# A change to a kernel

A Trainium2 kernel in raw Bass. Each change is traced through the code before it is run; then its result is given, and at the end why.

## The inputs

The reference program's inputs, by name, type and shape:

~~~text
x: float32 [32, 32, 512]
condB_thresholds: float32 [32]
condB_deltas: float32 [32]
condB_zeropoints: float32 [32]
itok_B_0_23: int32 [32]
L0_attn_in_proj_w: float32 [18560, 512]
L0_attn_conv_w: float32 [10240, 1, 4]
L0_attn_conv_b: float32 [10240]
L0_attn_dt_bias: float32 [128]
L0_attn_A_log: float32 [128]
L0_attn_D: float32 [128]
L0_attn_norm_w: float32 [8192]
L0_attn_out_w: float32 [512, 8192]
L0_cond2_W: float32 [512, 512]
L0_cond2_b: float32 [512]
L0_cond2_lora_As: float32 [32, 512, 16]
L0_cond2_lora_Bs: float32 [32, 16, 512]
L0_ffn_c1_w: float32 [16, 512]
L0_ffn_c2_w: float32 [1792, 16]
L0_ffn_w1: float32 [1792, 512]
L0_ffn_w2t: float32 [1792, 512]
~~~

## The kernel

This version passes the check below. Parts that the changes do not touch are left out, as marked.

~~~python
from contextlib import ExitStack
import concourse.bass as bass
from concourse import mybir
F32 = mybir.dt.float32
BF16 = mybir.dt.bfloat16
I32 = mybir.dt.int32
F32R = mybir.dt.float32r
ALU = mybir.AluOpType
ACT = mybir.ActivationFunctionType
AX = mybir.AxisListType
P = 128
B, L, HID = 32, 32, 512
TOK = B * L
TILES = TOK // P
HALF = TOK // 2
HT = TILES // 2
NB = P // L
K = HID // P
H, HP, NST, GROUPS, CK = 128, 64, 128, 8, 4
# ... lines 20 to 22 left out
SLOTS = CTILES // GROUPS
HEADS = 2
EPS = 1e-5
LEVELS = 32
NTH = 32
STEPS = NTH - 1
# ... lines 29 to 42 stand in the diff
BC_PAR = 2 * HID
WBC = 2 * HID + 2 * (CK + 1)
RING = 4
AHEAD = 2
PAIRS = SLOTS // 2
# ... lines 48 to 54 stand in the diff
        def sem(name):
            return ctx.enter_context(nc.semaphore(name))
        def wait(eng, s, value):
            if not isinstance(value, int) or value > 0:
                eng.wait_ge(s, value)
        ident = sb("ident", [P, P])
        neg_ident = sb("neg_ident", [P, P])
        ident16 = sb("ident16", [P, P], BF16)
        same_seq = sb("same_seq", [P, P])
        upto = sb("upto", [P, P])
        above = sb("above", [P, P])
        eye_pos = sb("eye_pos", [P, L])
        future = sb("future", [P, L])
# ... lines 68 to 74 stand in the diff
        xl = sb("xl", [P, K, TOK], F32R)
# ... lines 76 to 92 stand in the diff
        tmin = mx("tmin", [P, 1])
        twork = mx("twork", [P, 2, NTH])
        wdt = mx("wdt", [P, K * H])
        wdh, wdl = mx("wdh", [P, K * H], F32R), mx("wdl", [P, K * H], F32R)
        bias_dt = mx("bias_dt", [P, H])
        exp_a = mx("exp_a", [P, H])
# ... lines 99 to 130 left out
        w1h, w1l = sb("w1h", [P, K, FF], F32R), sb("w1l", [P, K, FF], F32R)
        eq = sb("eq", [P, NCH, FC // BLK, BLK], BF16)
        bmax, best = sb("bmax", [P, FC // BLK]), sb("best", [P, FC // BLK])
        c2s = sb("c2s", [RANK, FF])
# ... lines 135 to 146 stand in the diff
        hsel = sb("hsel", [P, NCH, FC])
        hth, htl = sb("hth", [P, FT, P], F32R), sb("htl", [P, FT, P], F32R)
        ps = {n: ctx.enter_context(nc.psum_tensor("ps_" + n, [P, 512], F32))
              for n in ("X", "G", "T", "Y", "O0", "O1", "O2", "O3")}
        pX, pG, pT, pY = ps["X"], ps["G"], ps["T"], ps["Y"]
        pO = [ps[f"O{j}"] for j in range(HT)]
        tab_in, x_in, x_again, acc_in, dt_in = sem("tab_in"), sem("x_in"), sem("x_again"), sem("acc_in"), sem("dt_in")
        const_ones, const_sel, const_done, const_dve = (
            sem("const_ones"), sem("const_sel"), sem("const_done"), sem("const_dve"))
        absx_done, sorted_done, mask_done, mask_free, mask_used, cell_done = (
            sem("absx_done"), sem("sorted_done"), sem("mask_done"), sem("mask_free"), sem("mask_used"), sem("cell_done"))
        dve_chain, act_chain = sem("dve_chain"), sem("act_chain")
        q_done, xh_done, xl_done = sem("q_done"), sem("xh_done"), sem("xl_done")
        dtp_done, dtz_done, act_dt, cum_mm, dts_done, cum_done = (
            sem("dtp_done"), sem("dtz_done"), sem("act_dt"), sem("cum_mm"), sem("dts_done"), sem("cum_done"))
        wdh_done, wdl_done = sem("wdh_done"), sem("wdl_done")
        raw_in = [sem(f"raw_in{i}") for i in range(2)]
        wo_in = [sem(f"wo_in{i}") for i in range(RING)]
        bd_in = sem("bd_in")
        wbc_in = sem("wbc_in")
        wh_done, wl_done, woh_done, wol_done, wbh_done, wbl_done = (
            sem("wh_done"), sem("wl_done"), sem("woh_done"), sem("wol_done"), sem("wbh_done"), sem("wbl_done"))
        bc_proj, x_proj, g_proj = sem("bc_proj"), sem("x_proj"), sem("g_proj")
        t_done, y_done, d_done, o_done = sem("t_done"), sem("y_done"), sem("d_done"), sem("o_done")
        cb_mm, v_done = sem("cb_mm"), sem("v_done")
        xt_done, xs_done, gate_done, gh_done = sem("xt_done"), sem("xs_done"), sem("gate_done"), sem("gh_done")
        gsq_done, exp_done, bc_act, tap_done = sem("gsq_done"), sem("exp_done"), sem("bc_act"), sem("tap_done")
        conv_step, conv_done = sem("conv_step"), sem("conv_done")
        bc_tap, bc_step, bc_conv = sem("bc_tap"), sem("bc_step"), sem("bc_conv")
        grp_done, m1_done, ddt_done, sco_done = sem("grp_done"), sem("m1_done"), sem("ddt_done"), sem("sco_done")
# ... lines 177 to 187 stand in the diff
            sem("f_hl"), sem("f_o"), sem("f_out"), sem("f_st"))
        block = ctx.enter_context(nc.Block())
        def run_groups(eng, body):
            body(0, 0)
            with eng.Fori(1, GROUPS - 1) as g:
# ... lines 193 to 198 left out
        def weights_at_rest(eng):
            for r in range(AHEAD):
                eng.wait_ge(raw_in[r], 16 * (2 * CTILES // 2 + 1))
                eng.wait_ge(wo_in[r], 16 * (2 * CTILES // RING + 1))
            eng.wait_ge(wbc_in, 16 * (2 * GROUPS + 1))
        def is_at(g, value):
            return isinstance(g, int) and g == value
        def seqs(ap):
            return ap.rearrange("p (b t) -> p b t", t=L)
# ... lines 208 to 213 left out
        def _(sp):
            for i, t in enumerate((th, deltas, zps)):
                sp.dma_start(tabs[:, i, 0:NTH], t.partition_broadcast(P)).then_inc(tab_in, 16)
            xi = masks[1].rearrange("p (k t) -> p k t", k=K)
            sp.dma_start(xi, x_cols[:, :, 0:HALF]).then_inc(x_in, 16)
            sp.dma_start(wdt[:, :], w_dt).then_inc(dt_in, 16)
            sp.dma_start(bias_dt[:, :], dt_bias.partition_broadcast(P)).then_inc(dt_in, 16)
            sp.dma_start(exp_a[:, :], a_log.partition_broadcast(P)).then_inc(dt_in, 16)
            sp.dma_start(wbc[:, :], w_bc[0]).then_inc(wbc_in, 16)
            for n in range(AHEAD):
# ... lines 224 to 231 stand in the diff
                if half == 2:
                    return
                d = g - half * GROUPS
                for s in range(SLOTS):
# ... lines 236 to 246 left out
                    if is_at(g, 0) and s == 2:
                        sp.wait_ge(xl_done, 1)
                        sp.dma_start(xi, x_cols[:, :, HALF:TOK]).then_inc(x_in, 16)
                    if finish and s == 0:
                        sp.wait_ge(mask_used, STEPS)
                        sp.dma_start(xi, x_cols[:, :, HALF:TOK]).then_inc(x_again, 16)
# ... lines 253 to 258 stand in the diff
                        for q in range(NB):
                            rows = slice(q * L, (q + 1) * L)
                            sp.dma_start(bd[rows, q, :], sco[rows, :]).then_inc(bd_in, 16)
            run_groups(sp, group)
# ... lines 263 to 270 stand in the diff
                if i >= 2:
                    sp.wait_ge(sl_done, i - 1)
                src = w1[:, i, :] if i < K else w2v[:, i - K, :]
                sp.dma_start(stage[:, i % 2, :], src).then_inc(stage_in[i % 2], 16)
            with sp.Fori(0, TILES) as t:
                sp.wait_ge(f_out, t + 1)
                sp.dma_start(out[t], acc[:, t, :]).then_inc(f_st, 16)
            sp.wait_ge(f_st, 16 * TILES)
        @block.gpsimd
# ... lines 280 to 288 stand in the diff
            def select(dst, src, op, fill, base, pattern, cm, step):
                if step:
                    pool.wait_ge(const_sel, step)
                nc.gpsimd.affine_select(out=dst, in_=src, compare_op=op, fill=fill, base=base,
                                        pattern=pattern, channel_multiplier=cm).then_inc(const_sel, 1)
            o_, s_, u_, a_, i_ = [t[:, :].rearrange("p (q i) -> p q i", q=NB)
                                  for t in (ones, same_seq, upto, above, ident)]
            select(s_, o_, ALU.is_ge, 0.0, 0, [[-L, NB], [0, L]], 1, 0)
            select(s_, s_, ALU.is_ge, 0.0, L - 1, [[L, NB], [0, L]], -1, 1)
# ... lines 298 to 303 stand in the diff
            nc.gpsimd.memset(bd[:, :, :], 0.0).then_inc(const_done, 1)
            def root(g):
                pool.wait_ge(var_read, g)
                nc.gpsimd.tensor_tensor(r4[:, :], v4[:, :], half_neg[:, :], ALU.pow).then_inc(r_done, 1)
            def group(g, half, quant=False, finish=False):
                for s in range(SLOTS if half < 2 else 1):
                    n = g * SLOTS + s
                    if s % 2 == 0 and half < 2:
# ... lines 312 to 315 left out
                        nc.gpsimd.tensor_tensor(
# ... lines 317 to 319 left out
                            ALU.mult).then_inc(m1_done, 1)
# ... lines 321 to 325 left out
                    src = gsq[:, :]
                    if s == 1:
                        wait(pool, v_done, g)
                        nc.gpsimd.tensor_tensor(gacc[:, :], src, ones[:, 0:1].broadcast_to([P, HALF]),
                                                ALU.mult).then_inc(gacc_done, 1)
                    else:
                        pool.wait_ge(gacc_done, n - 1)
# ... lines 333 to 338 stand in the diff
            def three(dst, terms, start=True, stop=True):
                for i, (sh, sl, mh, ml) in enumerate(terms):
                    pe.matmul(dst, sh, mh, start=(start and i == 0), stop=False)
                    pe.matmul(dst, sh, ml, start=False, stop=False)
                    mm = pe.matmul(dst, sl, mh, start=False, stop=(stop and i == len(terms) - 1))
                return mm
            def project(dst, hi, lo, half):
                tok = slice(half * HALF, (half + 1) * HALF)
                return three(dst[:, :], [(hi[:, k * P:(k + 1) * P], lo[:, k * P:(k + 1) * P],
                                          xh[:, k, tok], xl[:, k, tok]) for k in range(K)])
            def dt_projection(half):
                pe.wait_ge(wdl_done, 1)
                for j in range(HT):
                    at = (half * HT + j) * P
                    mm = three(pT[:, j * H:(j + 1) * H],
                               [(xh[:, k, at:at + P], xl[:, k, at:at + P], wdh[:, k * H:(k + 1) * H],
                                 wdl[:, k * H:(k + 1) * H]) for k in range(K)])
                mm.then_inc(dtp_done, 1)
            def running_sums(half):
                pe.wait_ge(dts_done, half + 1)
                pe.wait_ge(const_sel, 5)
                for j in range(HT):
                    mm = pe.matmul(pT[:, j * H:(j + 1) * H], upto[:, :], m1[:, :, :, :].rearrange(
                        "p j e i -> p (j e i)")[:, j * H:(j + 1) * H], start=True, stop=True)
                mm.then_inc(cum_mm, 1)
            def group(g, half, quant=False, finish=False):
                first = is_at(g, 0)
# ... lines 366 to 368 left out
                for s in range(SLOTS if half < 2 else 2):
# ... lines 370 to 396 left out
                    def turn_x():
                        pe.wait_ge(xs_done, n)
                        pe.wait_ge(exp_done, g * PAIRS + (s - 1) // 2 + 1 if s else g * PAIRS)
                        for j in range(HT):
                            mm = pe.transpose(pT[:, j * P:(j + 1) * P], xs[:, b1, j * P:(j + 1) * P], ident[:, :])
                        mm.then_inc(t_done, 1)
                    def y_products():
# ... lines 404 to 410 left out
                        for j in range(HT):
                            for e in range(HEADS):
                                at = (j * PH + e0 + e) * L
                                mm = pe.matmul(pY[e * HP:(e + 1) * HP, j * P:(j + 1) * P],
# ... lines 415 to 417 left out
                    def decay_sums():
# ... lines 419 to 421 left out
                        for j in range(HT):
                            dst = pT[:, j * PH * L:(j + 1) * PH * L]
# ... lines 424 to 428 left out
                            mm = pe.matmul(dst, ident16[:, :],
# ... lines 430 to 432 left out
                    def out_products():
# ... lines 434 to 438 left out
                        for j in range(HT):
                            at = slice(j * P, (j + 1) * P)
                            mm = three(pO[j][:, :], [(gh[:, b0, at], gl[:, b0, at], woh[:, b0, :], wol[:, b0, :])],
                                       start=(c == 0), stop=(c == SLOTS - 1))
                        mm.then_inc(o_done, 1)
                    def score_products():
                        pe.wait_ge(bc_act, 2 * (g + 1))
                        wait(pe, y2_done, SLOTS * g)
                        for j in range(HT):
                            mm = pe.matmul(pY[:, j * P:(j + 1) * P], bct[:, 0, j * P:(j + 1) * P],
                                           bct[:, 1, j * P:(j + 1) * P], start=True, stop=True)
                        mm.then_inc(cb_mm, 1)
                    def square_sums():
# ... lines 452 to 454 left out
                        for j in range(HT):
                            mm = pe.matmul(pG[:, j:j + 1], gacc[:, j * P:(j + 1) * P], ones[:, 0:1],
# ... lines 457 to 484 left out
                    else:
# ... lines 486 to 492 left out
                            out_products()
                        if own:
                            y_products()
                        if s == 1 and not first:
# ... lines 497 to 540 stand in the diff
                for i, bank in enumerate((pX, pG)):
                    at = slice(c * FC + i * FW, c * FC + (i + 1) * FW)
                    mm = pe.matmul(bank[:, 0:FW], vt[:, :], c2s[:, at], start=True, stop=True)
                mm.then_inc(f_i, 1)
            def neurons(n, c):
                wait(pe, f_sel, n)
                for i, bank in enumerate((pT, pY)):
                    at = slice(c * FC + i * FW, c * FC + (i + 1) * FW)
                    mm = three(bank[:, 0:FW], [(uh[:, k, :], ul[:, k, :], w1h[:, k, at], w1l[:, k, at])
                                               for k in range(K)])
                mm.then_inc(f_h, 1)
            def turn_h(n, c):
                pe.wait_ge(f_sel, n + 1)
                wait(pe, f_hl, n)
                for m in range(FT):
                    bank = (pO[1], pO[2])[m // 4]
                    mm = pe.transpose(bank[:, (m % 4) * P:(m % 4 + 1) * P], hsel[:, c, m * P:(m + 1) * P],
                                      ident[:, :])
                mm.then_inc(f_tr, 1)
            def ffn_out(n, c, t):
# ... lines 561 to 563 left out
                mm = three(pO[3][:, :], [(hth[:, m, :], htl[:, m, :], w2h[:, c * FT + m, :], w2l[:, c * FT + m, :])
# ... lines 565 to 594 left out
        def _(act):
            act.wait_ge(sorted_done, 1)
            act.wait_ge(x_in, 16)
            nc.scalar.activation(absx, masks[1], ACT.Abs).then_inc(absx_done, 1)
            act.wait_ge(absx_done, 1)
            def mask(step, b):
                act.wait_ge(mask_free, step + 1)
                nc.scalar.activation(masks[b], absx, ACT.Relu,
                                     bias=tneg[:, bass.ds(step + 1, 1)]).then_inc(mask_done, 1)
# ... lines 604 to 607 left out
            def high_part(dst, src):
                return nc.scalar.activation(dst, src, ACT.Copy)
            act.wait_ge(dt_in, 48)
            high_part(wdh[:, :], wdt[:, :]).then_inc(wdh_done, 1)
            act.wait_ge(wbc_in, 16)
            high_part(wbh[:, :], wbc[:, 0:2 * HID]).then_inc(wbh_done, 1)
# ... lines 614 to 619 stand in the diff
            def dt_functions(half):
                act.wait_ge(dtz_done, 2 * half + 1)
                nc.scalar.activation(ef, zf, ACT.Abs).then_inc(act_dt, 1)
                act.wait_ge(act_dt, 3 * half + 2)
# ... lines 624 to 626 left out
            def group(g, half, quant=False, finish=False):
                first = is_at(g, 0)
                for s in range(SLOTS if half < 2 else 1):
# ... lines 630 to 633 left out
                    def take_turned_x():
                        act.wait_ge(t_done, n)
                        nc.scalar.copy(xt[:, b1, :, :].rearrange("p j c -> p (j c)"), pT[:, :]).then_inc(xt_done, 1)
# ... lines 637 to 642 left out
                    if s == 0:
                        def bc_first_tap(i):
                            act.wait_ge(bc_proj, 2 * g + 1 + i)
                            wait(act, xs_done, SLOTS * g)
                            at = BC_PAR + i * (CK + 1) + CK - 1
# ... lines 648 to 653 left out
                        if own:
                            bc_first_tap(1)
                            for i in range(2):
                                act.wait_ge(bc_conv, 2 * g + 1 + i)
                                bias = wbc[:, BC_PAR + i * (CK + 1) + CK:BC_PAR + (i + 1) * (CK + 1)]
# ... lines 659 to 676 left out
                    if own and s == SLOTS - 1:
                        act.wait_ge(wbc_in, 16 * (g + 2))
                        high_part(wbh[:, :], wbc[:, 0:2 * HID]).then_inc(wbh_done, 1)
                    if own:
                        act.wait_ge(conv_done, n + 1)
                        nc.scalar.activation(xs[:, b0, :], xc[:, b0, :], ACT.Silu,
                                             bias=wo[:, s % RING, P_CB:P_CB + 1]).then_inc(xs_done, 1)
# ... lines 684 to 686 left out
                        nc.scalar.activation(gate[:, b0, :], pG[:, :], ACT.Silu).then_inc(gate_done, 1)
                    if own and s % 2 == 0:
                        act.wait_ge(d_done, g * PAIRS + s // 2 + 1)
                        nc.scalar.activation(dec[:, :, :, :].rearrange("p j e i -> p (j e i)"),
                                             pT[:, :], ACT.Exp).then_inc(exp_done, 1)
# ... lines 692 to 697 left out
                    if first and s == 4:
                        act.wait_ge(x_in, 32)
                        nc.scalar.activation(absx, masks[1], ACT.Abs).then_inc(absx_done, 1)
                    if lag1:
                        act.wait_ge(g_done, n)
                        nc.scalar.activation(gh[:, b1, :], gg[:, b1, :], ACT.Copy).then_inc(gh_done, 1)
# ... lines 704 to 739 stand in the diff
            def tile_input(t):
                wait(act, f_h, NCH * t)
                at = bass.ds(t * P, P)
                nc.scalar.activation(uh[:, :, :], xh[:, :, at].bitcast(F32), ACT.Copy)
                nc.scalar.activation(ul[:, :, :], xl[:, :, at].bitcast(F32), ACT.Copy).then_inc(f_ut, 1)
            def turned_high(count):
                act.wait_ge(f_tr, count)
                dst = hth[:, :, :].rearrange("p m c -> p (m c)")
                high_part(dst[:, 0:4 * P], pO[1][:, :])
                high_part(dst[:, 4 * P:FT * P], pO[2][:, 0:(FT - 4) * P]).then_inc(f_hh, 1)
# ... lines 750 to 755 stand in the diff
                router_input(t + 1)
                turned_high(NCH * t)
                turned_high(NCH * t + 1)
                tile_input(t + 1)
            for n in range(NCH * (TILES - 1), NCH * TILES + 1):
                turned_high(n)
        @block.vector
        def _(dve):
            chain = [0]
            def link(ins):
                chain[0] += 1
                ins.then_inc(dve_chain, 1)
                dve.wait_ge(dve_chain, chain[0])
            def low_part(dst, src, hi):
                return nc.vector.tensor_tensor(dst, src, hi.bitcast(F32), ALU.subtract)
# ... lines 771 to 787 left out
            def select(values, part, b, mask):
                return nc.vector.copy_predicated(values, mask.bitcast(I32), cell[:, b, part:part + 1].broadcast_to([P, QN]))
            start_selection()
            nc.vector.tensor_copy(cell[:, 0, :], tabs[:, 1:3, 1]).then_inc(mask_free, 2)
            def front_step(step, b):
# ... lines 793 to 798 left out
                select(zsel, 1, b, masks[b]).then_inc(mask_free, 1)
# ... lines 800 to 817 left out
            low_part(wdl[:, :], wdt[:, :], wdh[:, :]).then_inc(wdl_done, 1)
            dve.wait_ge(wbh_done, 1)
            low_part(wbl[:, :], wbc[:, 0:2 * HID], wbh[:, :]).then_inc(wbl_done, 1)
            dve.wait_ge(wh_done, 1)
            low_part(wl_[:, 0, :], wraw[:, 0, :], wh[:, 0, :]).then_inc(wl_done, 1)
            dve.wait_ge(x_again, 16)
            quantise(masks[0], masks[1], absx, dsel, zsel).then_inc(q_done, 8)
# ... lines 825 to 830 stand in the diff
            link(nc.vector.tensor_reduce(future[:, :], above[:, :].rearrange("p (q i) -> p i q", q=NB), AX.X, ALU.add))
            nc.vector.tensor_scalar(future16[:, :], future[:, :], MASKED, None, ALU.mult).then_inc(const_dve, 2)
            dve.wait_ge(const_dve, 3)
            dve.wait_ge(acc_in, 16)
            zf, ef, uf, lf, wf = dt_work()
            def dt_values(half):
# ... lines 837 to 839 left out
                nc.vector.tensor_tensor(th_(zf), th_(pT[:, :]), bias_dt[:, :].unsqueeze(1).broadcast_to([P, HT, H]),
                                        ALU.add).then_inc(dtz_done, 1)
                dve.wait_ge(act_dt, 3 * half + 3)
                nc.vector.tensor_scalar(uf, ef, 1.0, None, ALU.add).then_inc(dtz_done, 1)
# ... lines 844 to 860 left out
            def taps(src, dst, w, s_step, step, done):
                src, d = seqs(src), seqs(dst)
                for k in range(1, CK):
                    if k > 1:
                        dve.wait_ge(s_step, step + k - 1)
                    ins = nc.vector.scalar_tensor_tensor(out=d[:, :, k:], in0=src[:, :, :L - k],
# ... lines 867 to 871 left out
            def group(g, half, quant=False, finish=False):
                first = is_at(g, 0)
# ... lines 874 to 894 left out
                def scale_and_add():
# ... lines 896 to 899 left out
                    for j in range(HT):
                        a = acc[:, prev_half * HT + j, :]
                        ins = nc.vector.scalar_tensor_tensor(out=a, in0=pO[j][:, :], scalar=r4[:, j:j + 1], in1=a,
# ... lines 903 to 912 left out
                for s in range(SLOTS):
# ... lines 914 to 981 left out
                    if selecting:
                        select(zsel, 1, place, masks[place % 2]).then_inc(mask_used, 1)
                    if finish:
                        k, w = piece(s)
                        if s == 0:
                            dve.wait_ge(x_again, 32)
                            dve.wait_ge(mask_used, STEPS + 1)
                        p4 = [a.rearrange("p (k t) -> p k t", k=K)[:, k, w] for a in (masks[0], masks[1], absx, dsel, zsel)]
# ... lines 990 to 995 stand in the diff
                        ins = low_part(xl[:, k, at], p4[0], xh[:, k, at])
# ... lines 997 to 1038 stand in the diff
                iv = [b_[:, 0:FW].rearrange("p (n k) -> p n k", k=BLK) for b_ in (pX, pG)]
                e_ = eq[:, c, :, :]
                for i in range(2):
                    ins = nc.vector.tensor_reduce(bmax[:, i * HBK:(i + 1) * HBK], iv[i], AX.X, ALU.max)
                ins.then_inc(f_max, 1)
                dve.wait_ge(f_max, 2 * n + 1)
                for i in range(2):
                    ins = nc.vector.tensor_tensor(
# ... lines 1047 to 1050 left out
                nc.vector.tensor_tensor(e_, e_, rev[:, :, :], ALU.mult).then_inc(f_eq, 1)
# ... lines 1052 to 1056 left out
            def take_chosen(n, c):
# ... lines 1058 to 1060 left out
                for i in range(2):
                    ins = nc.vector.scalar_tensor_tensor(
# ... lines 1063 to 1065 left out
            def turned_low(count):
                dve.wait_ge(f_hh, count)
                dst, hi = (a[:, :, :].rearrange("p m c -> p (m c)") for a in (htl, hth))
                low_part(dst[:, 0:4 * P], pO[1][:, :], hi[:, 0:4 * P])
                low_part(dst[:, 4 * P:FT * P], pO[2][:, 0:(FT - 4) * P], hi[:, 4 * P:FT * P]).then_inc(f_hl, 1)
            def add_up(t, tile):
                dve.wait_ge(f_o, t)
                a = acc[:, tile, :].rearrange("p a n -> p (a n)")
                nc.vector.tensor_tensor(a, pO[3][:, :], a, ALU.add).then_inc(f_out, 1)
            def ffn_tile(t, first=False, last=False):
                n = NCH * t
                if first:
                    choose(0, 0)
                else:
# ... lines 1080 to 1085 stand in the diff
                if not last:
                    choose(n + 2, 0)
                take_chosen(n + 1, 1)
            ffn_tile(0, first=True)
            with dve.Fori(1, TILES - 1) as t:
                ffn_tile(t)
            ffn_tile(TILES - 1, last=True)
# ... lines 1093 to 1099 stand in the diff
    def tiles(w):
        m = w.shape[0] // P
        return w.reshape(m, P, K, P).transpose(0, 3, 2, 1).reshape(m, P, K * P)
    def again(a, n):
        return np.concatenate([a, a[:n]], axis=0)
    x = i["x"].reshape(TOK, HID)
# ... lines 1106 to 1114 left out
    return {
# ... lines 1116 to 1119 left out
        "zps": np.ascontiguousarray(i["condB_zeropoints"][::-1]),
        "itok": i["itok_B_0_23"],
        "w_raw": again(np.concatenate([tiles(x_), tiles(g_)], axis=2), AHEAD),
        "w_out": again(np.concatenate([ow, cwt[:CTILES], cbt[:CTILES], dd, nw], axis=2), AHEAD),
        "w_bc": again(np.concatenate([tiles(b_), tiles(c_), cwt[CTILES:nb], cbt[CTILES:nb], cwt[nb:], cbt[nb:]],
                                     axis=2), 1),
# ... lines 1126 to 1133 stand in the diff
        "c2": np.ascontiguousarray(i["L0_ffn_c2_w"].T),
        "w1": cols(i["L0_ffn_w1"]),
        "w2t": np.ascontiguousarray(i["L0_ffn_w2t"].reshape(NCH * FT, P, HID).transpose(1, 0, 2)).reshape(P, NCH * FT * HID),
    }
def kernel(**inputs):
    import numpy as np
# ... lines 1140 to 1152 left out
~~~

## The check

Each version is built for the chip and then run in the instruction-level simulator with its race detector on. The run must end, and the outputs must be finite and agree with the reference within bounds. A version can fail by a data race, a semaphore race, a deadlock, NaN or inf, wrong values, a read of memory that it has not written, or a refusal by the build. The simulator fills memory that was never written with NaN and refuses most reads of bytes that still belong to an earlier tile.

## Change 1, to the kernel above

~~~diff
--- before.py
+++ after.py
@@ -29,14 +29,16 @@
 TABLE = NTH + 1
 ROUND = 12582912.0
 MASKED = -1e30
-LORA = 32 * 16
+ADAPTERS = 32
 LORA_SCALE = 2.0
 FF, BLK, RANK = 1792, 32, 16
 NCH = 2
 FC = FF // NCH
 FT = FC // P
 FW = FC // 2
-SEQ_HALF = HALF // L
+SEQS = P // RANK
+LQ = B // SEQS
+LW = SEQS * L
 PAR = HID
 P_CW, P_CB, P_D, P_NW = PAR, PAR + CK, PAR + CK + 1, PAR + CK + 2
 WO = PAR + CK + 3
@@ -48,7 +50,7 @@
 PH = 2 * HEADS
 QSLOTS = (1, 3, 4, 5, 6)
 def build(nc, x_rows, x_cols, th, deltas, zps, itok, w_raw, w_out, w_bc, w_dt, dt_bias, a_log,
-          lora_a, lora_b, w2, b2, c1, c2, w1, w2t, out):
+          lora, lora_row, w2, b2, c1, c2, w1, w2t, out):
     with ExitStack() as ctx:
         def sb(name, shape, dt=F32):
             return ctx.enter_context(nc.sbuf_tensor(name, shape, dt))
@@ -68,7 +70,7 @@
         future16 = sb("future16", [P, L], BF16)
         ones = sb("ones", [P, P])
         half_neg = sb("half_neg", [P, HT])
-        slot_first = sb("slot_first", [P, K])
+        own_seq = sb("own_seq", [P, SEQS, L])
         rev = sb("rev", [P, FC // BLK, BLK], BF16)
         acc = sb("acc", [P, TILES, HID])
         xh = sb("xh", [P, K, TOK], F32R)
@@ -76,17 +78,29 @@
         c1s = sb("c1s", [P, K, RANK])
         c1h, c1l = sb("c1h", [P, K, RANK], F32R), sb("c1l", [P, K, RANK], F32R)
         bl = sb("bl", [P, K])
-        idx_i = sb("idx_i", [P, B], I32)
-        idx_f = sb("idx_f", [P, B])
-        pick = sb("pick", [P, K, B])
-        tmpb = sb("tmpb", [P, B])
+        idx_i = sb("idx_i", [P, LQ], I32)
+        idx_row = sb("idx_row", [P, 1], I32)
+        idx_f = sb("idx_f", [P, LQ])
+        idx_f32 = sb("idx_f32", [P, 1])
+        idx_at = sb("idx_at", [P, LQ], I32)
+        QN = K * HALF
+        selection = ExitStack()
+        absx, dsel, zsel, mask0 = (selection.enter_context(nc.sbuf_tensor(n, [P, QN], F32))[:, :]
+                                   for n in ("absx", "dsel", "zsel", "mask0"))
+        masks = [mask0, acc[:, HT:TILES, :].rearrange("p t n -> p (t n)")]
+        selection.close()
+        weights = ExitStack()
+        wlh, wll = (weights.enter_context(nc.sbuf_tensor(n, [P, K, HID], F32R)) for n in ("wlh", "wll"))
+        raw = ExitStack()
+        wl = raw.enter_context(nc.sbuf_tensor("wl", [P, K, HID], F32))
+        raw.close()
+        lg = weights.enter_context(nc.sbuf_tensor("lg", [P, LQ, 2 * HID], F32))
+        weights.close()
+        w2l = sb("w2l", [P, NCH * FT, HID], F32R)
+        uh, ul = sb("uh", [P, K, P], F32R), sb("ul", [P, K, P], F32R)
         mixer = ExitStack()
         def mx(name, shape, dt=F32):
             return mixer.enter_context(nc.sbuf_tensor(name, shape, dt))
-        QN = K * HALF
-        absx, dsel, zsel = mx("absx", [P, QN]), mx("dsel", [P, QN]), mx("zsel", [P, QN])
-        masks = [mx("mask0", [P, QN])[:, :], acc[:, HT:TILES, :].rearrange("p t n -> p (t n)")]
-        absx, dsel, zsel = absx[:, :], dsel[:, :], zsel[:, :]
         tabs = mx("tabs", [P, 3, TABLE])
         cell = mx("cell", [P, len(QSLOTS), 2])
         tneg = mx("tneg", [P, TABLE])
@@ -135,12 +149,10 @@
         vT = sb("vT", [RANK, TOK])
         vt = sb("vt", [RANK, P])
         linear = ExitStack()
-        x1T = linear.enter_context(nc.sbuf_tensor("x1T", [P, K, TOK], F32))
-        la, lb, wl = (linear.enter_context(nc.sbuf_tensor(n, [P, K, HID], F32)) for n in ("la", "lb", "wl"))
-        hm = linear.enter_context(nc.sbuf_tensor("hm", [P, K, HALF], F32))
+        lah, lal = (linear.enter_context(nc.sbuf_tensor(n, [P, LQ, K, P], F32R)) for n in ("lah", "lal"))
+        hm = linear.enter_context(nc.sbuf_tensor("hm", [P, LQ, LW], F32))
         linear.close()
-        w2h, w2l = sb("w2h", [P, NCH * FT, HID], F32R), sb("w2l", [P, NCH * FT, HID], F32R)
-        uh, ul = sb("uh", [P, K, P], F32R), sb("ul", [P, K, P], F32R)
+        w2h = sb("w2h", [P, NCH * FT, HID], F32R)
         staging = ExitStack()
         stage = staging.enter_context(nc.sbuf_tensor("stage", [P, 2, FF], F32))
         staging.close()
@@ -177,11 +189,13 @@
         y2_done, g_done, gl_done, cb_done = sem("y2_done"), sem("g_done"), sem("gl_done"), sem("cb_done")
         var_read, evac_done = sem("var_read"), sem("evac_done")
         gacc_done, r_done = sem("gacc_done"), sem("r_done")
-        small_in, lin_in, c2_in = sem("small_in"), sem("lin_in"), sem("c2_in")
+        small_in, lin_in, lora_in, c2_in = sem("small_in"), sem("lin_in"), sem("lora_in"), sem("c2_in")
+        idx_done, wlh_done, wll_done = sem("idx_done"), sem("wlh_done"), sem("wll_done")
         stage_in = [sem(f"stage_in{i}") for i in range(2)]
         sh_done, sl_done = sem("sh_done"), sem("sl_done")
-        e_t, e_tc, e_h, e_hm, e_u, e_uh, e_ul, e_v, e_vc = (
-            sem("e_t"), sem("e_tc"), sem("e_h"), sem("e_hm"), sem("e_u"), sem("e_uh"), sem("e_ul"),
+        e_la, e_lah, e_lal = sem("e_la"), sem("e_lah"), sem("e_lal")
+        e_t, e_th, e_tl, e_h, e_hm, e_u, e_uh, e_ul, e_v, e_vc = (
+            sem("e_t"), sem("e_th"), sem("e_tl"), sem("e_h"), sem("e_hm"), sem("e_u"), sem("e_uh"), sem("e_ul"),
             sem("e_v"), sem("e_vc"))
         f_vt, f_ut, f_i, f_h, f_max, f_eq, f_sel, f_tr, f_hh, f_hl, f_o, f_out, f_st = (
             sem("f_vt"), sem("f_ut"), sem("f_i"), sem("f_h"), sem("f_max"), sem("f_eq"), sem("f_sel"), sem("f_tr"), sem("f_hh"),
@@ -224,8 +238,11 @@
                 sp.dma_start(wraw[:, n, :], w_raw[n]).then_inc(raw_in[n], 16)
                 sp.dma_start(wo[:, n, :], w_out[n]).then_inc(wo_in[n], 16)
             sp.dma_start(acc[:, 0:HT, :], x_rows[:, 0:HT, :]).then_inc(acc_in, 16)
-            for dst, src in ((c1s[:, :, :], c1), (bl[:, :], b2), (idx_i[:, :], itok.partition_broadcast(P))):
+            for dst, src in ((c1s[:, :, :], c1), (bl[:, :], b2), (idx_row[:, :], lora_row)):
                 sp.dma_start(dst, src).then_inc(small_in, 16)
+            for q in range(LQ):
+                sp.dma_start(idx_i[:, q:q + 1],
+                             itok[q * SEQS:(q + 1) * SEQS].unsqueeze(1).broadcast_to([SEQS, RANK])).then_inc(small_in, 16)
             sp.wait_ge(mask_used, 1)
             sp.dma_start(xi, x_cols[:, :, 0:HALF]).then_inc(x_again, 16)
             def group(g, half, quant=False, finish=False):
@@ -253,6 +270,8 @@
                     if is_at(g, GROUPS) and s == 0:
                         sp.wait_ge(q_done, 16)
                         sp.dma_start(acc[:, HT:TILES, :], x_rows[:, HT:TILES, :]).then_inc(acc_in, 16)
+                        sp.wait_ge(xl_done, 2)
+                        sp.dma_start(wl[:, :, :], w2).then_inc(lin_in, 16)
                     if s % 2 == 0:
                         sp.wait_ge(sco_done, g * PAIRS + s // 2 + 1)
                         wait(sp, y_done, n)
@@ -263,8 +282,6 @@
             sp.wait_ge(evac_done, 2 * GROUPS)
             sp.wait_ge(gsq_done, 2 * CTILES)
             weights_at_rest(sp)
-            for dst, src in ((la, lora_a), (wl, w2), (lb, lora_b)):
-                sp.dma_start(dst[:, :, :], src).then_inc(lin_in, 16)
             sp.dma_start(c2s[:, :], c2).then_inc(c2_in, 16)
             w2v = w2t.rearrange("p (c n) -> p c n", n=FF)
             for i in range(2 * K):
@@ -280,9 +297,6 @@
         def _(pool):
             nc.gpsimd.memset(ones[:, :], 1.0).then_inc(const_ones, 1)
             nc.gpsimd.memset(half_neg[:, :], -0.5).then_inc(const_ones, 1)
-            for k in range(K):
-                nc.gpsimd.iota(slot_first[:, k:k + 1], pattern=[[0, 1]], base=P * k, channel_multiplier=1,
-                               allow_small_or_imprecise_dtypes=True).then_inc(const_ones, 1)
             nc.gpsimd.iota(rev[:, :, :], pattern=[[0, FC // BLK], [-1, BLK]], base=BLK, channel_multiplier=0,
                            allow_small_or_imprecise_dtypes=True).then_inc(const_ones, 1)
             pool.wait_ge(const_ones, 1)
@@ -298,6 +312,10 @@
             select(u_, s_, ALU.is_ge, 0.0, 0, [[L, NB], [1, L]], -1, 2)
             select(i_, o_, ALU.is_equal, 0.0, 0, [[L, NB], [1, L]], -1, 3)
             select(a_, s_, ALU.is_gt, 0.0, 0, [[-L, NB], [-1, L]], 1, 4)
+            select(own_seq[:, :, :], ones[:, 0:1].unsqueeze(2).broadcast_to([P, SEQS, L]), ALU.is_ge, 0.0, 0,
+                   [[-RANK, SEQS], [0, L]], 1, 5)
+            select(own_seq[:, :, :], own_seq[:, :, :], ALU.is_ge, 0.0, RANK - 1,
+                   [[RANK, SEQS], [0, L]], -1, 6)
             pool.wait_ge(const_sel, 5)
             nc.gpsimd.tensor_scalar(neg_ident[:, :], ident[:, :], -1.0, None, ALU.mult).then_inc(const_done, 1)
             nc.gpsimd.tensor_copy(ident16[:, :], ident[:, :]).then_inc(const_done, 1)
@@ -333,6 +351,13 @@
                         nc.gpsimd.tensor_tensor(gacc[:, :], gacc[:, :], src, ALU.add).then_inc(gacc_done, 1)
                 if half == 2:
                     root(g)
+                if is_at(g, GROUPS):
+                    pool.wait_ge(idx_done, 2)
+                    pool.wait_ge(wll_done, 1)
+                    for q in range(LQ):
+                        nc.gpsimd.indirect_dma_start(
+                            out=lg[:, q, :], out_offset=None, in_=lora,
+                            in_offset=bass.IndirectOffsetOnAxis(ap=idx_at[:, q:q + 1], axis=0)).then_inc(lora_in, 16)
             run_groups(pool, group)
         @block.tensor
         def _(pe):
@@ -497,44 +522,61 @@
                             square_sums()
             run_groups(pe, group)
             pe.wait_ge(evac_done, 2 * GROUPS)
+            base = [pO, [pX, pG, pT, pY]]
+            pe.wait_ge(lora_in, 16 * LQ)
+            pe.wait_ge(wll_done, 1)
             for t in range(TILES):
                 bank = (pX, pG)[t % 2]
                 if t >= 2:
-                    pe.wait_ge(e_tc, t - 1)
+                    pe.wait_ge(e_tl, t - 1)
                 for k in range(K):
                     mm = pe.transpose(bank[:, k * P:(k + 1) * P], acc[:, t, k * P:(k + 1) * P], ident[:, :])
                 mm.then_inc(e_t, 1)
-            pe.wait_ge(e_tc, TILES)
-            pe.wait_ge(lin_in, 16 * 3)
+                if t % 2:
+                    q, bank = t // 2, (pT, pY)[(t // 2) % 2]
+                    if q >= 2:
+                        pe.wait_ge(e_lal, q - 1)
+                    for k in range(K):
+                        mm = pe.transpose(bank[:, k * P:(k + 1) * P], lg[:, q, k * P:(k + 1) * P], ident[:, :])
+                    mm.then_inc(e_la, 1)
+            def linear(h, o):
+                tok = slice(h * HALF, (h + 1) * HALF)
+                three(base[h][o][:, :], [(wlh[:, k, o * P:(o + 1) * P], wll[:, k, o * P:(o + 1) * P],
+                                          xh[:, k, tok], xl[:, k, tok]) for k in range(K)], stop=False)
+            def adapters_first(h):
+                for q in range(2 * h, 2 * h + 2):
+                    tok = slice(q * LW, (q + 1) * LW)
+                    mm = three((pX, pG)[h][:, (q % 2) * LW:(q % 2 + 1) * LW],
+                               [(lah[:, q, k, :], lal[:, q, k, :], xh[:, k, tok], xl[:, k, tok]) for k in range(K)])
+                mm.then_inc(e_h, 1)
+            def adapters_second(h):
+                pe.wait_ge(e_hm, h + 1)
+                for o in range(K):
+                    for q in range(2 * h, 2 * h + 2):
+                        mm = pe.matmul(base[h][o][:, (q % 2) * LW:(q % 2 + 1) * LW],
+                                       lg[:, q, HID + o * P:HID + (o + 1) * P], hm[:, q, :], start=False, stop=(q % 2 == 1))
+                    mm.then_inc(e_u, 1)
+            pe.wait_ge(e_tl, HT)
+            for o in range(K):
+                linear(0, o)
+            pe.wait_ge(e_lal, LQ)
+            pe.wait_ge(e_tl, TILES)
+            for h in range(2):
+                adapters_first(h)
+            for o in (2, 3):
+                linear(1, o)
+            adapters_second(0)
+            pe.wait_ge(e_hm, 2)
+            for o in (0, 1):
+                linear(1, o)
+            adapters_second(1)
             for h in range(2):
                 tok = slice(h * HALF, (h + 1) * HALF)
-                for m in range(K):
-                    if h:
-                        pe.wait_ge(e_hm, m + 1)
-                    for k in range(K):
-                        mm = pe.matmul((pX, pG, pT, pY)[m][:, :], la[:, k, m * P:(m + 1) * P], x1T[:, k, tok],
-                                       start=(k == 0), stop=(k == K - 1))
-                    mm.then_inc(e_h, 1)
-                for o in range(K):
-                    if h:
-                        pe.wait_ge(e_ul, o + 1)
-                        if o == 0:
-                            pe.wait_ge(e_vc, 1)
-                    for k in range(K):
-                        pe.matmul(pO[o][:, :], wl[:, k, o * P:(o + 1) * P], x1T[:, k, tok],
-                                  start=(k == 0), stop=False)
-                    if o == 0:
-                        pe.wait_ge(e_hm, K * (h + 1))
-                    for m in range(K):
-                        mm = pe.matmul(pO[o][:, :], lb[:, m, o * P:(o + 1) * P], hm[:, m, :],
-                                       start=False, stop=(m == K - 1))
-                    mm.then_inc(e_u, 1)
                 pe.wait_ge(e_ul, K * (h + 1))
-                three(pO[0][0:RANK, :], [(c1h[:, k, :], c1l[:, k, :], xh[:, k, tok], xl[:, k, tok])
+                three(pO[h][0:RANK, :], [(c1h[:, k, :], c1l[:, k, :], xh[:, k, tok], xl[:, k, tok])
                                          for k in range(K)]).then_inc(e_v, 1)
             pe.wait_ge(c2_in, 16)
             pe.wait_ge(e_vc, 2)
-            pe.wait_ge(e_hm, 2 * K)
             pe.wait_ge(sl_done, K)
             def router(n, c):
                 wait(pe, f_eq, 3 * (n - 1) + 1)
@@ -614,6 +656,8 @@
             act.wait_ge(raw_in[0], 16)
             high_part(wh[:, 0, :], wraw[:, 0, :]).then_inc(wh_done, 1)
             nc.scalar.activation(exp_a[:, :], exp_a[:, :], ACT.Exp).then_inc(act_dt, 1)
+            act.wait_ge(small_in, 16 * (3 + LQ))
+            high_part(c1h[:, :, :], c1s[:, :, :]).then_inc(act_chain, 1)
             act.wait_ge(q_done, 8)
             high_part(xh[:, :, 0:HALF], masks[0].rearrange("p (k t) -> p k t", k=K)).then_inc(xh_done, 8)
             zf, ef, uf, lf, wf = dt_work()
@@ -704,36 +748,44 @@
                         if not (first and s < 2):
                             act.wait_ge(gacc_done, n - 1)
                         nc.scalar.activation(gsq[:, :], gg[:, b1, :], ACT.Square).then_inc(gsq_done, 1)
+                    if is_at(g, GROUPS) and s == 4:
+                        act.wait_ge(lin_in, 16)
+                        high_part(wlh[:, :, :], wl[:, :, :]).then_inc(wlh_done, 1)
                     if finish:
                         k, w = piece(s)
                         act.wait_ge(q_done, 8 + s + 1)
                         high_part(xh[:, k, HALF + w.start:HALF + w.stop],
                                   masks[0].rearrange("p (k t) -> p k t", k=K)[:, k, w]).then_inc(xh_done, 1)
             run_groups(act, group)
-            act.wait_ge(small_in, 48)
-            high_part(c1h[:, :, :], c1s[:, :, :]).then_inc(act_chain, 1)
             weights_at_rest(act)
-            for t in range(TILES):
-                act.wait_ge(e_t, t + 1)
-                nc.scalar.copy(x1T[:, :, t * P:(t + 1) * P],
-                               (pX, pG)[t % 2][:, :].rearrange("p (k c) -> p k c", k=K)).then_inc(e_tc, 1)
             def split_high(i):
                 act.wait_ge(stage_in[i % 2], 16 * (i // 2 + 1))
                 dst = w1h[:, i, :] if i < K else w2h[:, :, :].rearrange("p m n -> p (m n)")[:, (i - K) * FF:(i - K + 1) * FF]
                 high_part(dst, stage[:, i % 2, :]).then_inc(sh_done, 1)
+            for t in range(TILES):
+                act.wait_ge(e_t, t + 1)
+                high_part(xh[:, :, t * P:(t + 1) * P],
+                          (pX, pG)[t % 2][:, :].rearrange("p (k c) -> p k c", k=K)).then_inc(e_th, 1)
+                if t % 2:
+                    q = t // 2
+                    act.wait_ge(e_la, q + 1)
+                    high_part(lah[:, q, :, :].rearrange("p k c -> p (k c)"), (pT, pY)[q % 2][:, :]).then_inc(e_lah, 1)
+            split_high(0)
+            split_high(1)
             for h in range(2):
                 tok = slice(h * HALF, (h + 1) * HALF)
-                split_high(2 * h)
+                act.wait_ge(e_u, K * (h + 1))
                 for o in range(K):
-                    act.wait_ge(e_u, K * h + o + 1)
-                    nc.scalar.activation(xh[:, o, tok], pO[o][:, :], ACT.Identity, bias=bl[:, o:o + 1]).then_inc(e_uh, 1)
-                split_high(2 * h + 1)
+                    bank = (pO, (pX, pG, pT, pY))[h][o]
+                    nc.scalar.activation(xh[:, o, tok], bank[:, :], ACT.Identity, bias=bl[:, o:o + 1]).then_inc(e_uh, 1)
+                if h == 0:
+                    split_high(2)
+                    split_high(3)
+            for h in range(2):
                 act.wait_ge(e_v, h + 1)
-                nc.scalar.copy(vT[:, tok], pO[0][0:RANK, :]).then_inc(e_vc, 1)
+                nc.scalar.copy(vT[:, h * HALF:(h + 1) * HALF], pO[h][0:RANK, :]).then_inc(e_vc, 1)
             act.wait_ge(e_ul, 2 * K)
             act.wait_ge(e_vc, 2)
-            for i in range(K, 2 * K):
-                split_high(i)
             def router_input(t):
                 wait(act, f_i, NCH * t)
                 nc.scalar.copy(vt[:, :], vT[:, bass.ds(t * P, P)]).then_inc(f_vt, 1)
@@ -750,6 +802,8 @@
             router_input(0)
             tile_input(0)
             router_input(1)
+            for i in range(K, 2 * K):
+                split_high(i)
             turned_high(1)
             tile_input(1)
             with act.Fori(1, TILES - 1) as t:
@@ -825,6 +879,14 @@
             dve.wait_ge(q_done, 8)
             dve.wait_ge(xh_done, 8)
             low_part(xl[:, :, 0:HALF], masks[0].rearrange("p (k t) -> p k t", k=K), xh[:, :, 0:HALF]).then_inc(xl_done, 1)
+            dve.wait_ge(small_in, 16 * (3 + LQ))
+            link(nc.vector.tensor_scalar(idx_f[:, :], idx_i[:, :], float(ADAPTERS - 1), 0.0, ALU.min, ALU.max))
+            nc.vector.tensor_copy(idx_f32[:, :], idx_row[:, :]).then_inc(idx_done, 1)
+            dve.wait_ge(idx_done, 1)
+            nc.vector.tensor_scalar(idx_at[:, :], idx_f[:, :], float(RANK), idx_f32[:, :], ALU.mult, ALU.add
+                                    ).then_inc(idx_done, 1)
+            dve.wait_ge(act_chain, 1)
+            link(low_part(c1l[:, :, :], c1s[:, :, :], c1h[:, :, :]))
             dve.wait_ge(const_sel, 5)
             nc.vector.tensor_reduce(eye_pos[:, :], ident[:, :].rearrange("p (q i) -> p i q", q=NB), AX.X,
                                     ALU.add).then_inc(const_dve, 1)
@@ -990,6 +1052,9 @@
                         quantise(*p4).then_inc(q_done, 1)
                     if not (first and s < 1):
                         g_low(s, n)
+                    if is_at(g, GROUPS) and s == 4:
+                        dve.wait_ge(wlh_done, 1)
+                        low_part(wll[:, :, :], wl[:, :, :], wlh[:, :, :]).then_inc(wll_done, 1)
                     if finish:
                         dve.wait_ge(xh_done, 8 + s + 1)
                         at = slice(HALF + w.start, HALF + w.stop)
@@ -997,42 +1062,42 @@
                         if s == SLOTS - 1:
                             ins.then_inc(xl_done, 1)
             run_groups(dve, group)
-            dve.wait_ge(small_in, 48)
-            dve.wait_ge(const_ones, 7)
-            dve.wait_ge(act_chain, 1)
-            link(low_part(c1l[:, :, :], c1s[:, :, :], c1h[:, :, :]))
-            link(nc.vector.tensor_copy(idx_f[:, :], idx_i[:, :]))
-            for k in range(K):
-                link(nc.vector.tensor_scalar(pick[:, k, :], idx_f[:, :], -float(RANK), slot_first[:, k:k + 1],
-                                             ALU.mult, ALU.add))
-                link(nc.vector.tensor_scalar(tmpb[:, :], pick[:, k, :], 0.0, LORA_SCALE, ALU.is_ge, ALU.mult))
-                link(nc.vector.scalar_tensor_tensor(out=pick[:, k, :], in0=pick[:, k, :], scalar=RANK - 0.5,
-                                                    in1=tmpb[:, :], op0=ALU.is_lt, op1=ALU.mult))
+            weights_at_rest(dve)
             def split_low(i):
                 dve.wait_ge(sh_done, i + 1)
                 flat = w2l[:, :, :].rearrange("p m n -> p (m n)"), w2h[:, :, :].rearrange("p m n -> p (m n)")
                 at = slice((i - K) * FF, (i - K + 1) * FF)
                 dst, hi = (w1l[:, i, :], w1h[:, i, :]) if i < K else (flat[0][:, at], flat[1][:, at])
                 low_part(dst, stage[:, i % 2, :], hi).then_inc(sl_done, 1)
+            for t in range(TILES):
+                dve.wait_ge(e_th, t + 1)
+                at = slice(t * P, (t + 1) * P)
+                low_part(xl[:, :, at], (pX, pG)[t % 2][:, :].rearrange("p (k c) -> p k c", k=K),
+                         xh[:, :, at]).then_inc(e_tl, 1)
+                if t % 2:
+                    q = t // 2
+                    dve.wait_ge(e_lah, q + 1)
+                    low_part(lal[:, q, :, :].rearrange("p k c -> p (k c)"), (pT, pY)[q % 2][:, :],
+                             lah[:, q, :, :].rearrange("p k c -> p (k c)")).then_inc(e_lal, 1)
+            for h in range(2):
+                dve.wait_ge(e_h, h + 1)
+                nc.vector.scalar_tensor_tensor(
+                    out=hm[:, 2 * h:2 * h + 2, :], in0=(pX, pG)[h][:, :].rearrange("p (q t) -> p q t", q=2),
+                    scalar=LORA_SCALE, in1=own_seq[:, :, :].rearrange("p b t -> p (b t)").unsqueeze(1)
+                    .broadcast_to([P, 2, LW]), op0=ALU.mult, op1=ALU.mult).then_inc(e_hm, 1)
+            split_low(0)
+            split_low(1)
             for h in range(2):
                 tok = slice(h * HALF, (h + 1) * HALF)
-                if h:
-                    dve.wait_ge(e_u, K)
-                for m in range(K):
-                    dve.wait_ge(e_h, K * h + m + 1)
-                    nc.vector.tensor_tensor(
-                        seqs(hm[:, m, :]), seqs((pX, pG, pT, pY)[m][:, :]),
-                        pick[:, m, h * SEQ_HALF:(h + 1) * SEQ_HALF].unsqueeze(2).broadcast_to([P, SEQ_HALF, L]),
-                        ALU.mult).then_inc(e_hm, 1)
-                split_low(2 * h)
                 for o in range(K):
+                    bank = (pO, (pX, pG, pT, pY))[h][o]
                     dve.wait_ge(e_uh, K * h + o + 1)
-                    nc.vector.scalar_tensor_tensor(out=xl[:, o, tok], in0=pO[o][:, :], scalar=bl[:, o:o + 1],
+                    nc.vector.scalar_tensor_tensor(out=xl[:, o, tok], in0=bank[:, :], scalar=bl[:, o:o + 1],
                                                    in1=xh[:, o, tok].bitcast(F32), op0=ALU.add,
                                                    op1=ALU.subtract).then_inc(e_ul, 1)
-                split_low(2 * h + 1)
-            for i in range(K, 2 * K):
-                split_low(i)
+                if h == 0:
+                    split_low(2)
+                    split_low(3)
             NBK, HBK = FC // BLK, FW // BLK
             def choose(n, c):
                 dve.wait_ge(f_i, n + 1)
@@ -1080,6 +1145,9 @@
                     turned_low(n)
                 choose(n + 1, 1)
                 take_chosen(n, 0)
+                if first:
+                    for i in range(K, 2 * K):
+                        split_low(i)
                 if not first:
                     add_up(t, bass.ds(t - 1, 1))
                 turned_low(n + 1)
@@ -1093,7 +1161,7 @@
             turned_low(NCH * TILES)
             add_up(TILES, slice(TILES - 1, TILES))
 _ORDER = ["x_rows", "x_cols", "th", "deltas", "zps", "itok", "w_raw", "w_out", "w_bc", "w_dt", "dt_bias", "a_log",
-          "lora_a", "lora_b", "w2", "b2", "c1", "c2", "w1", "w2t"]
+          "lora", "lora_row", "w2", "b2", "c1", "c2", "w1", "w2t"]
 def _layout(np, i):
     def cols(w):
         return np.ascontiguousarray(w.T.reshape(K, P, w.shape[0]).transpose(1, 0, 2))
@@ -1126,8 +1194,9 @@
         "w_dt": cols(d_).reshape(P, K * H),
         "dt_bias": i["L0_attn_dt_bias"],
         "a_log": i["L0_attn_A_log"],
-        "lora_a": np.ascontiguousarray(i["L0_cond2_lora_As"].transpose(1, 0, 2).reshape(K, P, LORA).transpose(1, 0, 2)),
-        "lora_b": np.ascontiguousarray(i["L0_cond2_lora_Bs"].reshape(K, P, HID).transpose(1, 0, 2)),
+        "lora": np.concatenate([i["L0_cond2_lora_As"].transpose(0, 2, 1), i["L0_cond2_lora_Bs"]],
+                               axis=2).reshape(ADAPTERS * RANK, 2 * HID),
+        "lora_row": (np.arange(P, dtype=np.int32) % RANK).reshape(P, 1),
         "w2": cols(i["L0_cond2_W"]),
         "b2": np.ascontiguousarray(i["L0_cond2_b"].reshape(K, P).T),
         "c1": cols(i["L0_ffn_c1_w"]),
~~~

### Trace

1. Hunks in order.
 - Constants: `ADAPTERS`, SEQS=128/16=8, LQ=32/8=4, LW=256.
 - Arguments: `lora`, `lora_row`. `slot_first` becomes `own_seq`.
 - SBUF: `selection` (absx, dsel, zsel, mask0), `weights` (wlh, wll, wl or lg), then `w2l`, `uh`, `ul` on the same bytes. `lah`, `lal`, `hm` sit under `w2h`. `stage` is closed before `hsel`, `hth`, `htl`.
 - Semaphores: lora_in, idx_done, wlh_done, wll_done, e_la, e_lah, e_lal, e_th, e_tl.
 - SP: `small_in` gets 7 DMAs; `wl` is loaded in group 8.
 - Pool: iotas dropped, two `own_seq` selects, four gathers.
 - PE: the linear stage is rewritten over pO and pX/pG/pT/pY.
 - ACT: c1h moved early, wlh split, the tile loop writes xh, and splits 4..7 move after `router_input(1)`.
 - DVE: index arithmetic, wll, xl, lal, hm, and splits 4..7 move into `ffn_tile(0)`.
 - Host layout: one combined LoRA table.

2. Space under `selection`. Each of absx, dsel, zsel and mask0 is 4·512·4=8192 B, 32768 in all. wlh and wll take 16384 and lg takes 4·1024·4=16384. w2l is 14·512·4=28672, and uh with ul is 4096, giving 32768. The regions match exactly. Small persistent tensors change by under 200 B.

3. Does loading `wl` over zsel come too early? SP waits `q_done` 16 and `xl_done` 2. The second increment is on the `low_part` at s=7 of the finishing group, which itself waited `xh_done` 16. All quantise reads and mask0 reads precede it. ACT writes wlh after `lin_in` 16, DVE writes wll after `wlh_done`, and Pool gathers into lg after `wll_done` 1 and `idx_done` 2. The gathers are ordered behind every reader of wl and mask0.

4. Gather indices. The clamp to 0..31, times 16, plus p%16 gives rows 0..511 of a [512, 1024] table. `idx_done` is 1 after the copy and 2 after idx_at. Four DMAs share lora_in, and PE waits for the total of 64, so partial counts do not mislead. The source `broadcast_to([SEQS, RANK])` is [8,16] against a destination [128,1]: 128 elements each, in the same order. Whether the builder insists on equal shapes is not shown.

5. `own_seq`: p-16b>=0 and 15+16b-p>=0 select the 16 partitions of sequence b. The select waits are 5 and 6, and the count ends at 7. The removed `const_ones, 7` wait guarded `rev`; its iota now precedes much later Pool work. The visible Pool work that DVE depends on through the groups (r4 from `root`) comes after both `rev` and `own_seq` on that FIFO engine. No fault is found from printed lines.

6. PSUM in the linear stage. linear(0,o) fills pO after evac_done. adapters_first(h) uses pX and pG after `e_tl` 8. linear(1,2) and linear(1,3) use pT and pY after `e_lal` 4. linear(1,0) and linear(1,1) wait `e_hm` 2. Two `start=True` groups in one bank in adapters_first run one after the other on disjoint columns, and the first is complete, so cleared bits do no harm. c1 products go to pO[0] after e_ul 4 and pO[1] after e_ul 8, both already evacuated.

7. xh overwrite: ACT waits `e_u` 4(h+1), and PE issues linear and adapters_first for half h before those increments. The Trainium skill's TensorE page says matmuls complete in program order, so the reads are over.

8. Reuse of w2h and w2l. ACT splits 4..7 follow `e_u` 8, so lah, lal and hm are dead. DVE splits 4..7 write w2l after `e_ul`, so wlh, wll and lg are dead. uh and ul lie on the tail of lg and are written after `e_ul` 8. These are closed.

9. Does `stage` die before its successor tensors live? `stage` is 2·1792·4=14336 B, `staging.close()` follows, and the next allocations are hsel [P,2,896] = 7168 B, then hth and htl at 3584 B each: 14336 in all. Hence hsel[:,0,:] occupies the first 3584 B of stage slot 0, hsel[:,1,:] the rest of slot 0, and hth and htl occupy slot 1. The removed code ran `for i in range(K, 2 * K): split_low(i)` before any FFN tile, so stage was dead by then.

10. New order on DVE in `ffn_tile(0, first=True)`: choose(0,0), choose(1,1), take_chosen(0,0), and only then split_low(4..7). `turn_h(0,0)` waits f_sel 1 and reads `hsel[:, c, ...]`, so take_chosen must write hsel[:,0,:]; its output line is left out, but no other producer of hsel is shown. SP loads chunk 4 into stage slot 0 after `sl_done` 3, satisfied by split_low(2) long before. That DMA increments stage_in[0] to 48, which only ACT's split_high(4) awaits.

11. Is take_chosen(0,0) ordered against that load or against split_high(4)? It follows f_i, f_eq and f_h work from PE. PE's `router` and `neurons` need vt and uh from router_input(0), tile_input(0) and router_input(1), all ahead of split_high(4) in ACT's stream. Before these, PE waits on `sl_done` only for `K`. DVE awaits `sh_done` 5 only inside split_low(4), after its hsel write. So the DMA write and ACT's read of stage[:,0,:] are unordered with the DVE write. If the DMA has landed, split_low(4) reads hsel values in place of weights. If it lands later, or chunk 6 lands after sl_done 5, it overwrites hsel while PE's turn_h(0,0) reads it. The conflict stands on every schedule.

12. Slot 1: hth is written by turned_high(1), after ACT's split_high(7), yet DVE's split_low(7) still reads stage slot 1. `turned_high` waits only f_tr and has no wait on sl_done 8. This is a second unordered pair.

13. No wait cycle appears: sh_done 5 needs router_input(1), which needs f_i 2, which choose(0,0) releases. Wrong values would also follow, but the detector should meet the unordered access first. The forecast is a data race on the bytes shared by stage and hsel. The remaining doubt is the hidden output line of take_chosen and the DMA shape of step 4.

Verdict before the run: it fails with a data race (chance of passing: 5 in 100).

### Result

The version failed with a data race.

~~~text
RaceCondition: Single-core race (core 0)
WRITE(hsel) without proper synchronization with prior op READ(stage) which is Activation instruction #1284, but this WRITE is only synchronized with Activation instructions through #1282.
Prior Instruction I-5876 : ACT Activation wait:S[stage_in0]>=48 out=[dt.float32r@w2h_set:[[7168, 128], [1, 1792]]] in=[dt.float32@stage_set:[[3584, 128], [1, 1792]], 0, 1, 0] func=ActivationFunctionType.Copy  update:S[sh_done]++1
Current Instruction I-7605 : DVE TensorScalarPtr wait:S[f_h]>=1 out=[dt.float32@hsel_set:[[1792, 128], [1, 448]]] in=[dt.float32@ps_T_set:[[512, 128], [1, 448]], 0, dt.bfloat16@eq_set:[[1792, 128], [1, 448]]] op0=AluOpType.max reverse0=False op1=AluOpType.mult reverse1=False apply_transpose=False is_tensor_scalar_addr=False is_scalar_tensor_tensor=True is_tensor_tensor_scan=False negate_second_output=False 
~~~

## Trying a fix

Steps 10 to 12 found this. The current DVE write is `take_chosen(0, 0)` into `hsel`; the prior ACT read is `split_high(4)` of `stage`, waiting `stage_in0` 48. A repair can put all of DVE's late splits before that write; this also orders slot 1's `hth`.

~~~diff
--- before.py
+++ after.py
@@ -1145,8 +1145,8 @@
                     turned_low(n)
                 choose(n + 1, 1)
-                take_chosen(n, 0)
                 if first:
                     for i in range(K, 2 * K):
                         split_low(i)
+                take_chosen(n, 0)
                 if not first:
                     add_up(t, bass.ds(t - 1, 1))
~~~

DVE passes `sh_done` 8 before writing `hsel`, so the stage loads and both engines' reads are over. `turned_high(1)` needs `f_sel` 1, now later than `split_low(7)`. No cycle appears: the splits on ACT need `f_i` 2, which needs only `choose(0, 0)`. No space or count changes. What remains is a hidden second fault in the FFN loop or in the rewritten arithmetic, which the first run never compared. Chance of passing: 87 in 100.

The patched version failed with a data race.

~~~text
RaceCondition: Single-core race (core 0)
WRITE(hsel) without proper synchronization with prior op READ(stage) which is DVE instruction #1802, but this WRITE is only synchronized with DVE instructions through #1801.
Prior Instruction I-7608 : DVE TensorTensor wait:S[sh_done]>=7 out=[dt.float32r@w2l_set+3584:[[7168, 128], [1, 1792]]] in=[dt.float32@stage_set:[[3584, 128], [1, 1792]], dt.float32@w2h_set+3584:[[7168, 128], [1, 1792]]] op=AluOpType.subtract  update:S[sl_done]++1
Current Instruction I-7613 : DVE TensorScalarPtr wait:S[f_h]>=1 out=[dt.float32@hsel_set:[[1792, 128], [1, 448]]] in=[dt.float32@ps_T_set:[[512, 128], [1, 448]], 0, dt.bfloat16@eq_set:[[1792, 128], [1, 448]]] op0=AluOpType.max reverse0=False op1=AluOpType.mult reverse1=False apply_transpose=False is_tensor_scalar_addr=False is_scalar_tensor_tensor=True is_tensor_tensor_scan=False negate_second_output=False 
~~~

### A second try, on top of the first

The first cause was right and the patch fell short: ACT's reads of `stage` no longer show, but the reordered DVE stream leaves a pair of its own. The prior is `split_low(6)`, DVE #1802, waiting `sh_done` 7 and reading slot 0; the current write of `hsel` in `take_chosen(0, 0)` is known only after #1801. That is `split_low(5)`: SP waits `sl_done` 6 before loading chunk 7, ACT splits it, and `split_low(7)` waits `sh_done` 8. Nothing ahead of the `hsel` write waits for `sl_done` 7 or 8, and program order alone is not counted. A repair must make DVE wait for its eighth split, `sl_done` 2 * K, before `take_chosen(n, 0)`. Waiting there also covers `split_low(7)` in slot 1 against `htl`, and, through `f_sel` and `f_tr`, against ACT's write of `hth`.

~~~diff
--- before.py
+++ after.py
@@ -1148,4 +1148,5 @@
                     for i in range(K, 2 * K):
                         split_low(i)
+                    dve.wait_ge(sl_done, 2 * K)
                 take_chosen(n, 0)
                 if not first:
~~~

Eight splits each add one to `sl_done`, so 8 is reached exactly when the last has completed, and every increment is already issued ahead of the wait, so it cannot block forever. The `hsel` write then follows every use of `stage` on SP, ACT and DVE. The remaining risk is a fault beyond this point, in the FFN loop or the final comparison, which neither run reached. Chance of passing: 87 in 100.

The patched version passed the check.

The run confirms that no race remains in the simulator; the patched version was not run on a chip. The patch cures the fault. It puts `take_chosen(0, 0)`, and PE's `turn_h(0, 0)` behind it, after all the late splits; ACT's order stays. The second try's "must" is too strict: the splits could likely stand before `choose(n + 1, 1)`, whose wait on `f_max` would cover them, untested. The first try's "needs only `choose(0, 0)`" is false: `pe.wait_ge(c2_in, 16)` and `pe.wait_ge(sl_done, K)` also precede the router. Its "both engines' reads are over" is also false by the check's rule: `sh_done` 8 covers ACT's reads but not those of DVE's last splits.

## Why change 1 failed

SBUF tensors that share bytes need a wait or, within one engine, an explicit drain between the last use of one and the first write of the other, where a compute instruction makes either access. The rule comes from `staging.close()` and the messages. Before the change, DVE ran every `split_low` before its first tile, so its waits on `sh_done` preceded the first write of `hsel`.

Before the change, `choose` supplied it after the splits: DVE waits on `f_max`, which a later DVE instruction raises, so the splits before it are covered. The first patch put the splits after both calls of `choose` and left no such wait; `dve.wait_ge(sl_done, 2 * K)` supplies it.

A chip could be harmed by the cross-engine pair, because the Trainium skill's overview describes engines as synchronized only through semaphores, so weights or chosen neurons could be overwritten (not run). Whether a chip could break the pair within DVE is not shown: for that pair, the wait on `sl_done` may only satisfy the check.

The trace in hindsight. The forecast was right. Steps 9 to 11 decided it: the byte overlap, the new DVE order, and the missing `sh_done` 5 before the write. The first message names the pair of step 11. Two details of step 11 are false. `f_eq` is raised by DVE in `choose`, not by PE. The work ahead of `take_chosen(0, 0)` does not need `router_input(1)`: the message orders the write only after ACT instructions through #1282, and `router_input(1)` is the one instruction between that and `split_high(4)`, #1284. Neither changes the forecast. Step 4 left the shape of the index DMA open; the patched version keeps it, so builder and simulator accept it. Step 10 inferred the write of `hsel` from left-out lines of `take_chosen`, and the message confirms it. The pair of step 12 was not reported by any run; in the patched version `turned_high(1)` follows `f_sel` 1, which comes after DVE's wait for `sl_done` 8. The pair within DVE was not a fault of the order that the trace examined: it came with the first patch.

To carry over. When staging work is moved later in a kernel whose staging buffer is closed and reused, compute which later tensors share its bytes, and find for each a wait that puts its first write after the last staging load and read on every engine, the writing engine included.
